# A change to a kernel

A Trainium2 kernel in raw Bass. Each change is traced through the code before it is run; then its result is given, and at the end why.

## The inputs

From the reference program:

~~~python
kernel_name = 'mk_recurrent_d1_jaxref_r8_88a42d'
~~~

The reference program's inputs, by name, type and shape:

~~~text
L0_attn_hidden_states: float32 [8, 512, 256]
L0_attn_Wq: float32 [256, 32, 64]
L0_attn_bq: float32 [32, 64]
L0_attn_Wk: float32 [256, 8, 64]
L0_attn_bk: float32 [8, 64]
L0_attn_Wv: float32 [256, 8, 64]
L0_attn_bv: float32 [8, 64]
L0_attn_Wo: float32 [32, 64, 256]
L0_attn_bo: float32 [256]
L0_attn_sinks: float32 [32]
L0_ffn_weight: float32 [256, 256]
L0_ffn_weight_scale: float32 []
L0_ffn_bias: float32 [256]
~~~

## The kernel

This version passes the check below. Parts that the changes do not touch are left out, as marked.

~~~python
from contextlib import ExitStack
import numpy as np
import concourse.bass as bass
import concourse.mybir as mybir
F32 = mybir.dt.float32
F32R = mybir.dt.float32r
BF16 = mybir.dt.bfloat16
U32 = mybir.dt.uint32
ALU = mybir.AluOpType
ACT = mybir.ActivationFunctionType
AX = mybir.AxisListType
P = 128
BATCH, SEQ, M = 8, 512, 256
HEADS, KV, D = 32, 8, 64
GROUP = HEADS // KV
TILES = SEQ // P
KT = M // P
HALF = D // 2
QUAD = P // HALF
QUADS = KV // QUAD
STEPS = BATCH * KV
NR = GROUP
DV = D + 1
V_SLOTS = KV + 1
W_K, W_V, W_Q = 0, QUADS * 2 * P, QUADS * 2 * P + KV * D
W_ALL = W_Q + KV * 2 * P
WINDOW = 128
WAVELENGTH = 150000.0
SCALE = D ** -0.25
LN_EPS = 1e-5
FP8_MAX, SCALE_EPS = 448.0, 1e-7
MASKED = -1e30
LOWEST = -3e38
EXPONENT_BITS = 0x7F800000
FP8_MIN_NORMAL = 2.0 ** -6
ROUND_TO_4_BITS = 1.5 * 2.0 ** 20
NP = 6
SIGMOID_LOWEST = -87.0
W_CHUNKS, O_CHUNKS = 3 * KT, 4
N_CHUNKS = W_CHUNKS + O_CHUNKS + 1
FFN_CHUNK = W_CHUNKS + 1
ROWS = (BATCH - 1) * TILES
CHUNK_ORDER = (0, 1, 2, 3, 6, 4, 7, 5, 8, 9, 10)
Q_IN = 16 * 2
K_HIGH_IN = 16 * 4
K_LOW_IN = 16 * 2
BLOCKS = [[k for k in (t - 1, t + 1, t) if 0 <= k < TILES] for t in range(TILES)]
FIRST = [sum(len(b) for b in BLOCKS[:t]) for t in range(TILES + 1)]
CUT = [sum(len(b) - 1 for b in BLOCKS[:t]) for t in range(TILES + 1)]
NB, NCUT = FIRST[-1], CUT[-1]
def upto(eng, sem, count):
    if count > 0:
        eng.wait_ge(sem, count)
def stand_apart(eng, passed):
    eng.sem_inc(passed, 1)
def back(step, q, n):
    return (step, q - n) if q >= n else (step - 1, q - n + TILES)
def high_count(n):
    return CHUNK_ORDER.index(n) + 1
def low_count(n):
    return CHUNK_ORDER.index(n) - KT + 1
def real(step):
    return 0 <= step < STEPS
def window(q):
    k0 = max(q - 1, 0)
    return k0, (min(q + 1, TILES - 1) - k0 + 1) * P
# ... lines 67 to 80 left out
def ffn_at(n, k, q):
    slots = ((5, 0), (6, 0)) if n == 0 else ((1, 0), (1, 2))
    return slots.index((k, q)) if 0 <= n < BATCH and (k, q) in slots else None
def heads_at(it, q):
    return (0, 2, 1, 3) if it >= 0 and q == 0 or it >= 0 and chunk_at(it // KV, it % KV, q) is not None else (0, 1, 2, 3)
def gated_window_attention(nc, x, w_all, b_q, b_k, b_v, w_o, b_o, sinks, w_ffn, w_scale, b_ffn, rope_cos, rope_sin,
# ... lines 87 to 90 left out
    with ExitStack() as ctx:
        def sb(name, shape, dt):
            return ctx.enter_context(nc.sbuf_tensor(name, shape, dt))
# ... lines 94 to 104 left out
        cos = sb("cos", [P, SEQ], F32)
        sin = sb("sin", [P, SEQ], F32)
# ... lines 107 to 113 left out
        x_res = sb("x_res", [P, TILES, M], F32)
        xq = sb("xq", [P, TILES, M], BF16)
# ... lines 116 to 133 left out
        q_even = sb("q_even", [P, SEQ], F32)
        ident_raw = q_even[:, 0:P]
        q_odd = sb("q_odd", [P, SEQ], F32)
        q_first = sb("q_first", [P, SEQ], F32)
        q_second = sb("q_second", [P, SEQ], F32)
        q_first_hi = sb("q_first_hi", [P, SEQ], F32)
        q_second_hi = sb("q_second_hi", [P, SEQ], F32)
# ... lines 141 to 144 left out
        qT_full = sb("qT_full", [P, 2, GROUP, SEQ], F32R)
# ... lines 146 to 150 left out
        neg_parts = sb("neg_parts", [P, 2, 2, NR], F32R)
        junk = sb("junk", [P, 2, 3 * P], BF16)
        row_max = sb("row_max", [P, 2, 2, GROUP], F32)
        sink_exp = sb("sink_exp", [P, 2, TILES, GROUP], F32)
        prob_all = sb("prob_all", [P, NP * GROUP * P], F32)
        prob = prob_all[:, :].rearrange("p (s n) -> p s n", s=NP)
        den = sb("den", [P, GROUP], F32)
        rden = sb("rden", [P, GROUP], F32)
        o_norm = sb("o_norm", [P, GROUP, D], F32)
        oT_hi = sb("oT_hi", [P, 2, KT * P], F32R)
        oT_lo = sb("oT_lo", [P, 2, KT * P], F32R)
        def bank(name):
            return ctx.enter_context(nc.psum_tensor(name, [P, 512], F32))
# ... lines 164 to 168 left out
        def sem(name):
            return ctx.enter_context(nc.semaphore(name))
# ... lines 171 to 176 left out
        s_w_lo_done = sem("w_lo_done")
# ... lines 178 to 180 left out
        s_row_bn = sem("row_bn")
        s_row_stat = sem("row_stat")
# ... lines 183 to 185 left out
        s_row_done = sem("row_done")
# ... lines 187 to 204 left out
        s_ffn_exp = sem("ffn_exp")
# ... lines 206 to 219 left out
        s_rope = sem("rope")
        s_first_hi = sem("first_hi")
        s_second_hi = sem("second_hi")
        s_first_lo = sem("first_lo")
        s_second_lo = sem("second_lo")
        s_qT_first_in = sem("qT_first_in")
        s_qT_second_in = sem("qT_second_in")
# ... lines 227 to 264 left out
        chunks += [(w_o[:, j * wide:(j + 1) * wide], wo_hi[:, j * wide:(j + 1) * wide],
                    wo_lo[:, j * wide:(j + 1) * wide]) for j in range(O_CHUNKS)]
        chunks.insert(FFN_CHUNK, (w_ffn, ffn_hi[:, :], ffn_lo[:, :]))
        spare = [prob_all[:, i * wide:(i + 1) * wide] for i in range(3)] + \
            [buf[:, :, :].rearrange("p t m -> p (t m)") for buf in (gate, x_res, ffn_e, x_late)]
        chunk_at_first = (0, 1, 2, 3, 6, 6, 2, 5, 6, 6, 4)
        x_at_first = (4, 0, 1, 3, 4, 3, 4)
        def raw(n):
            return spare[chunk_at_first[n]]
        def first_x(m):
            return spare[x_at_first[m - 1]].rearrange("p (t m) -> p t m", m=M)
        @block.sync
        def _(sp):
            def load_first_x(m):
                sp.dma_start(first_x(m), x_rows[m]).then_inc(first_x_in[m - 1], 16)
            def load_chunk(n):
                sp.dma_start(raw(n), chunks[n][0]).then_inc(chunk_in[n], 16)
            def keys_high_in(t):
                quad, r = t // QUAD, slice(t % QUAD, P, QUAD)
                sp.wait_ge(s_k_hi, 2 * quad + 2)
                upto(sp, s_score_pe, NB * (t - 2))
                upto(sp, s_kT_high_in, K_HIGH_IN * t)
                for row, part in ((0, k_first_hi), (HALF, k_second_hi), (D, k_first_hi), (D + HALF, k_second_hi)):
                    sp.dma_start(kT_high[row:row + HALF, t % 3, :].bitcast(F32), part[r, :]).then_inc(s_kT_high_in, 16)
            def keys_low_in(t):
                quad, r = t // QUAD, slice(t % QUAD, P, QUAD)
                sp.wait_ge(s_k_lo, 2 * quad + 2)
                upto(sp, s_score_pe, NB * (t - 2))
                upto(sp, s_kT_low_in, K_LOW_IN * t)
                for row, part in ((0, k_first), (HALF, k_second)):
                    sp.dma_start(kT_low[row:row + HALF, t % 3, :].bitcast(F32), part[r, :]).then_inc(s_kT_low_in, 16)
            def queries_in(a, second):
                row, low, high, ready, done = (HALF, q_second, q_second_hi, s_second_lo, s_qT_second_in) if second else \
                    (0, q_first, q_first_hi, s_first_lo, s_qT_first_in)
                upto(sp, s_score_pe, NB * (a - 1))
                sp.wait_ge(ready, a + 1)
                upto(sp, done, Q_IN * a)
                sp.dma_start(qT_full[row:row + HALF, a % 2, :, :].bitcast(F32), low[:, :]).then_inc(done, 16)
                sp.dma_start(qT_full[D + row:D + row + HALF, a % 2, :, :].bitcast(F32), high[:, :]).then_inc(done, 16)
            def first_queries_in():
                for row, part, ready, done in ((D, q_first_hi, s_first_hi, s_qT_first_in),
                                               (D + HALF, q_second_hi, s_second_hi, s_qT_second_in),
                                               (0, q_first, s_first_lo, s_qT_first_in),
                                               (HALF, q_second, s_second_lo, s_qT_second_in)):
                    sp.wait_ge(ready, 1)
                    sp.dma_start(qT_full[row:row + HALF, 0, :, :].bitcast(F32), part[:, :]).then_inc(done, 16)
            def highs_in(b):
                sp.wait_ge(s_qT_first_in, Q_IN * (b + 1))
                sp.wait_ge(s_qT_second_in, Q_IN * (b + 1))
                upto(sp, s_qT_high_in, 16 * b)
                sp.dma_start(qT_high[0:D, b % 2, :, :].bitcast(F32), qT_full[D:2 * D, b % 2, :, :].bitcast(F32)) \
                    .then_inc(s_qT_high_in, 16)
            def result(n, j):
                sp.wait_ge(s_fin_done, n * 2 + j + 1)
                sp.dma_start(out_t[n][:, 2 * j:2 * j + 2, :], x_res[:, 2 * j:2 * j + 2, :]).then_inc(s_out_put, 16)
            def step(it):
                n, k = it // KV, it % KV
                t, a, b = it + 2, it + 2, it + 1
                if real(b):
                    highs_in(b)
                if real(t) and t % QUAD:
                    keys_high_in(t)
                    keys_low_in(t)
                if real(t) and k == 2:
                    keys_high_in(t)
                    keys_low_in(t)
                if real(t) and k == 6:
                    keys_high_in(t)
                if it == 0:
                    sp.wait_ge(s_late_lo_done, low_count(4))
                    load_chunk(5)
                    sp.wait_ge(s_row_done, 4)
                    load_first_x(6)
                if it == 1:
                    sp.wait_ge(s_row_done, 5)
                    load_first_x(7)
                if it == 4:
                    sp.wait_ge(s_xq_done, 2)
                    sp.dma_start(x_in[:, :, :], x_t[1]).then_inc(s_x_got, 16)
                if real(a):
                    queries_in(a, False)
                    queries_in(a, True)
                if real(t) and k == 6:
                    keys_low_in(t)
                if k == 0 and n >= 1:
                    result(n - 1, 0)
                    result(n - 1, 1)
                if it == 0:
                    sp.wait_ge(s_late_lo_done, low_count(5))
                    load_chunk(8)
                if it == 1:
                    sp.wait_ge(s_late_lo_done, low_count(8))
                    load_chunk(9)
                if it == 2:
                    sp.wait_ge(s_row_done, 7)
                    load_chunk(10)
                if it == 6 or k == 4 and 1 <= n < BATCH:
                    if n == 0:
                        sp.wait_ge(s_late_lo_done, low_count(10))
                    else:
                        sp.wait_ge(s_out_put, 32 * n)
                    sp.dma_start(x_res[:, :, :], x_t[n]).then_inc(s_res_got, 16)
                if k == KV - 1 and 0 <= n < BATCH - 2:
                    sp.wait_ge(s_xq_done, 2 * n + 4)
                    sp.dma_start(x_in[:, :, :], x_t[n + 2]).then_inc(s_x_got, 16)
# ... lines 370 to 373 left out
            load_chunk(3)
            for dst, src in turns:
                sp.dma_start(dst, src).then_inc(s_turn_in, 16)
            load_first_x(1)
            for dst, src in consts:
                sp.dma_start(dst, src).then_inc(s_const_in, 16)
            sp.wait_ge(s_w_lo_done, 1)
            load_first_x(2)
            load_chunk(4)
            sp.wait_ge(s_late_lo_done, low_count(2))
            load_chunk(6)
            sp.wait_ge(s_w_lo_done, 2)
            load_first_x(3)
            load_chunk(FFN_CHUNK)
            sp.wait_ge(s_late_lo_done, low_count(3))
            load_first_x(4)
            keys_high_in(0)
            first_queries_in()
            keys_low_in(0)
            sp.wait_ge(s_row_done, 1)
            load_first_x(5)
            step(-1)
            for it in range(STEPS + 1):
                step(it)
            sp.wait_ge(s_out_put, 32 * BATCH)
        @block.gpsimd
        def _(pool):
            nc.gpsimd.memset(ident_raw, 0.0).then_inc(s_id_memset, 1)
            nc.gpsimd.memset(mask[:, :], 0.0).then_inc(s_id_memset, 1)
            nc.gpsimd.memset(eps_all[:, :], LN_EPS).then_inc(s_id_memset, 1)
            nc.gpsimd.memset(minus_half_all[:, :], -0.5).then_inc(s_id_memset, 1)
            nc.gpsimd.memset(v[:, :, :, :], 1.0).then_inc(s_id_memset, 1)
            pool.wait_ge(s_id_memset, 5)
            nc.gpsimd.affine_select(out=ident_raw, in_=ident_raw, compare_op=ALU.not_equal, fill=1.0, base=0,
                                    pattern=[[-1, P]], channel_multiplier=1).then_inc(s_id_ready, 1)
# ... lines 409 to 412 left out
            def rstd_of(i):
                pool.wait_ge(s_ln_stat, i + 1)
                nc.gpsimd.tensor_tensor(rstd[:, :], moments[:, :, 1], eps_all[:, 0:TILES], ALU.add).then_inc(s_ln_eps, 1)
                pool.wait_ge(s_ln_eps, i + 1)
                nc.gpsimd.tensor_tensor(rstd[:, :], rstd[:, :], minus_half_all[:, 0:TILES], ALU.pow).then_inc(s_ln_rstd, 1)
            def rows_rstd(first, last):
                pool.wait_ge(s_row_stat, last)
                i = slice((first - 1) * TILES, last * TILES)
                nc.gpsimd.tensor_tensor(x_rstd[:, i], x_moments[:, i, 1], eps_all[:, i], ALU.add).then_inc(s_row_eps, 1)
                pool.wait_ge(s_row_eps, 2 if first > 1 else 1)
                nc.gpsimd.tensor_tensor(x_rstd[:, i], x_rstd[:, i], minus_half_all[:, i], ALU.pow) \
                    .then_inc(s_row_rstd, 1)
            def chunk_low(n):
                pool.wait_ge(s_w_hi_done, high_count(n))
                _, hi, lo = chunks[n]
                nc.gpsimd.tensor_tensor(lo, raw(n), hi.bitcast(F32), ALU.subtract).then_inc(s_late_lo_done, 1)
            def turn_even(a):
                pool.wait_ge(s_even_done, a)
                upto(pool, s_qT_first_in, Q_IN * a)
                upto(pool, s_qT_second_in, Q_IN * a)
                nc.gpsimd.tensor_tensor(q_first[:, :], q_even[:, :], cos[:, :], ALU.mult).then_inc(s_rope, 1)
                nc.gpsimd.tensor_tensor(q_second[:, :], q_even[:, :], sin[:, :], ALU.mult).then_inc(s_rope, 1)
            def turn_odd(a):
                pool.wait_ge(s_odd_done, a)
                nc.gpsimd.tensor_tensor(q_second_hi[:, :], q_odd[:, :], sin[:, :], ALU.mult).then_inc(s_rope, 1)
                pool.wait_ge(s_rope, 6 * a + 3)
                nc.gpsimd.tensor_tensor(q_first[:, :], q_first[:, :], q_second_hi[:, :], ALU.subtract) \
                    .then_inc(s_rope, 1)
            def turn_rest(a):
                nc.gpsimd.tensor_tensor(q_odd[:, :], q_odd[:, :], cos[:, :], ALU.mult).then_inc(s_rope, 1)
                pool.wait_ge(s_rope, 6 * a + 5)
                nc.gpsimd.tensor_tensor(q_second[:, :], q_second[:, :], q_odd[:, :], ALU.add).then_inc(s_rope, 1)
            def first_sums():
                pool.wait_ge(s_rope, 3)
                nc.gpsimd.tensor_tensor(q_first[:, :], q_first[:, :], q_second_hi[:, :], ALU.subtract) \
                    .then_inc(s_rope, 1)
                pool.wait_ge(s_rope, 5)
                nc.gpsimd.tensor_tensor(q_second[:, :], q_second[:, :], q_odd[:, :], ALU.add).then_inc(s_rope, 1)
            def first_low(a):
                pool.wait_ge(s_first_hi, a + 1)
                nc.gpsimd.tensor_tensor(q_first[:, :], q_first[:, :], q_first_hi[:, :], ALU.subtract) \
                    .then_inc(s_first_lo, 1)
            def second_low(a):
                pool.wait_ge(s_second_hi, a + 1)
                nc.gpsimd.tensor_tensor(q_second[:, :], q_second[:, :], q_second_hi[:, :], ALU.subtract) \
                    .then_inc(s_second_lo, 1)
            def keys_sum(quad):
                pool.wait_ge(s_k_turned, 4 * quad + 4)
                nc.gpsimd.tensor_tensor(k_first[:, :], k_first[:, :], k_first_hi[:, :], ALU.subtract) \
                    .then_inc(s_k_summed, 1)
                nc.gpsimd.tensor_tensor(k_second[:, :], k_second[:, :], k_second_hi[:, :], ALU.add) \
                    .then_inc(s_k_summed, 1)
            def keys_low(quad):
                pool.wait_ge(s_k_hi, 2 * quad + 2)
                nc.gpsimd.tensor_tensor(k_first[:, :], k_first[:, :], k_first_hi[:, :], ALU.subtract) \
                    .then_inc(s_k_lo, 1)
                nc.gpsimd.tensor_tensor(k_second[:, :], k_second[:, :], k_second_hi[:, :], ALU.subtract) \
                    .then_inc(s_k_lo, 1)
            def finish(n, j):
                pool.wait_ge(s_gated, n * 2 + j + 1)
                pool.wait_ge(s_res_got, 16 * n + 16)
                nc.gpsimd.tensor_tensor(x_res[:, 2 * j:2 * j + 2, :], x_res[:, 2 * j:2 * j + 2, :],
                                        gate[:, 2 * j:2 * j + 2, :], ALU.add).then_inc(s_fin_done, 1)
            def cut(c, q):
                for n, k in enumerate(BLOCKS[q]):
                    if k == q:
                        continue
                    pool.wait_ge(s_exp_done, NB * c + FIRST[q] + n + 1)
                    sign = 1 if k > q else -1
                    pr = prob[:, q % 2 * 3 + n, :].rearrange("p (h n) -> p h n", h=GROUP)
# ... lines 483 to 486 left out
            def step(it):
                n, k = it // KV, it % KV
                a = it + 2
                quad = 2 * n + 1 + k // 4
                new_keys = k in (2, 6) and quad < BATCH * QUADS
                for q in range(TILES):
                    if (k, q) == (1, 2) and 1 <= n < BATCH - 1:
                        rstd_of(n + 1)
                    if it == 0 and q == 0:
                        chunk_low(4)
                    if it == 2 and q == 3:
                        rows_rstd(5, 7)
                    if real(it):
                        cut(it, q)
                    if q == 1 and real(a):
                        turn_even(a)
                        turn_odd(a)
                    if (k, q) in ((2, 0), (6, 2)) and new_keys:
                        keys_sum(quad)
                    if (k, q) == (2, 0) and new_keys:
                        keys_low(quad)
                    if q == 2 and real(a):
                        first_low(a)
                        turn_rest(a)
                    if q == 3 and real(a):
                        second_low(a)
                    if (k, q) == (6, 3) and new_keys:
                        keys_low(quad)
                    if k == 0 and n >= 1 and q == 3:
                        finish(n - 1, 0)
                        finish(n - 1, 1)
                    if it == 0 and q == 0:
                        chunk_low(FFN_CHUNK)
                    if it == 0 and q == 3:
                        chunk_low(5)
                    if it == 4 and q == 3:
                        rstd_of(1)
                    if it == 1 and q == 0:
                        rows_rstd(1, 4)
                    if it == 1 and q == 3:
                        chunk_low(8)
                    if it == 3 and q == 0:
                        chunk_low(9)
                    if it == 3 and q == 3:
                        chunk_low(10)
            rstd_of(0)
            chunk_low(2)
            chunk_low(3)
            keys_sum(0)
            first_sums()
            first_low(0)
            second_low(0)
            keys_low(0)
            chunk_low(6)
            turn_even(1)
            turn_odd(1)
            turn_rest(1)
            first_low(1)
            second_low(1)
            for it in range(STEPS + 1):
                step(it)
        @block.scalar
        def _(act):
            def chunk_high(n):
                act.wait_ge(chunk_in[n], 16)
                if n == FFN_CHUNK:
                    act.wait_ge(s_const_in, 16 * len(consts))
                    nc.scalar.activation(raw(n), raw(n), ACT.Copy, scale=scale_w[:, 0:1]).then_inc(s_w_scaled, 1)
                    act.wait_ge(s_w_scaled, 1)
                nc.scalar.activation(chunks[n][1], raw(n), ACT.Copy).then_inc(s_w_hi_done, 1)
            act.wait_ge(s_id_ready, 3)
            nc.scalar.activation(ident_b[:, :], ident_raw, ACT.Copy).then_inc(s_id_ready, 1)
            nc.scalar.activation(ident_r[:, :], ident_raw, ACT.Copy).then_inc(s_id_ready, 1)
            def x_high(m, k):
                act.wait_ge(s_xT_pe, m * KT + k + 1)
                nc.scalar.activation(xT_hi[:, k, :], ring[2 - k][:, :], ACT.Copy).then_inc(s_xT_hi_done, 1)
            def xq_turned(m, k):
                act.wait_ge(s_xqT_pe, m * KT + k + 1)
                nc.scalar.activation(xqT[:, k, :], ring[2 - k][:, :], ACT.Copy).then_inc(s_xqT_done, 1)
            def scale_x(m):
                act.wait_ge(s_inv_ready, 1)
                act.wait_ge(s_xn_done, m + 1)
                act.wait_ge(s_xT_pe, m * KT + KT)
                nc.scalar.activation(x_in[:, :, :], x_in[:, :, :], ACT.Copy, scale=inv_scale[:, 0:1]) \
                    .then_inc(s_x_scaled, 1)
            def ffn_exp(n, j):
                act.wait_ge(s_ffn_clamped, n * 2 + j + 1)
                e = ffn_e if n else ffn_e_first
                nc.scalar.activation(e[:, :, :], e[:, :, :], ACT.Exp, scale=-1.0) \
                    .then_inc(s_ffn_exp, 1)
            def exps(c, q, n):
                act.wait_ge(s_score_pe, NB * c + FIRST[q] + n + 1)
                nc.scalar.activation(prob[:, q % 2 * 3 + n, :], score[(FIRST[q] + n) % 2][:, :], ACT.Exp) \
                    .then_inc(s_exp_done, 1)
            def even_out(a):
                act.wait_ge(s_q_pe, 2 * a + 1)
                act.wait_ge(s_rope, 6 * (a - 1) + 2)
                nc.scalar.activation(q_even[:, :], ring[1][:, :], ACT.Identity,
                                     bias=q_bias[:, a % KV * 2:a % KV * 2 + 1]).then_inc(s_even_done, 1)
            def odd_out(a):
                act.wait_ge(s_q_pe, 2 * a + 2)
                upto(act, s_rope, 6 * a)
                nc.scalar.activation(q_odd[:, :], ring[1][:, :], ACT.Identity,
                                     bias=q_bias[:, a % KV * 2 + 1:a % KV * 2 + 2]).then_inc(s_odd_done, 1)
            def first_high(a):
                act.wait_ge(s_rope, 6 * a + (4 if a else 5))
                nc.scalar.activation(q_first_hi[:, :].bitcast(F32R), q_first[:, :], ACT.Copy).then_inc(s_first_hi, 1)
            def second_high(a):
                act.wait_ge(s_rope, 6 * a + 6)
                nc.scalar.activation(q_second_hi[:, :].bitcast(F32R), q_second[:, :], ACT.Copy) \
                    .then_inc(s_second_hi, 1)
            def keys_first_high(quad):
                act.wait_ge(s_k_summed, 2 * quad + 2)
                nc.scalar.activation(k_first_hi[:, :].bitcast(F32R), k_first[:, :], ACT.Copy).then_inc(s_k_hi, 1)
            def keys_second_high(quad):
                nc.scalar.activation(k_second_hi[:, :].bitcast(F32R), k_second[:, :], ACT.Copy).then_inc(s_k_hi, 1)
            def max_rows(s, pair):
                act.wait_ge(s_max_turned_pe, 2 * s + pair + 1)
                for h in range(GROUP):
                    last = nc.scalar.activation(qT_high[D:D + NR, s % 2, h, pair * 2 * P:(pair + 1) * 2 * P],
                                                ring[2][0:NR, 0:2 * P], ACT.Copy, scale=ident[0:NR, h:h + 1])
                last.then_inc(s_max_rows_done, 1)
            def sinks_out(s, pair):
                act.wait_ge(s_neg_done, 2 * s + pair + 1)
                for h in range(GROUP):
                    col = s % KV * GROUP + h
                    last = nc.scalar.activation(sink_exp[:, s % 2, 2 * pair:2 * pair + 2, h],
                                                neg_parts[:, pair, :, h].bitcast(F32), ACT.Exp,
                                                bias=sink[:, col:col + 1])
                last.then_inc(s_sink_done, 1)
            def negated(s, pair):
                act.wait_ge(s_max_done, TILES * GROUP * s + 2 * GROUP * (pair + 1))
                upto(act, s_max_turned_pe, 2 * s + pair - 1)
                nc.scalar.activation(neg_parts[:, pair, :, :], row_max[:, pair, :, :], ACT.Copy, scale=-1.0) \
                    .then_inc(s_neg_done, 1)
            def o_high(c, q):
                act.wait_ge(s_oT_pe, TILES * c + q + 1)
                nc.scalar.activation(oT_hi[:, q % 2, :], ring[2][:, 0:KT * P], ACT.Copy).then_inc(s_oT_hi_done, 1)
            def step(it):
                n, k = it // KV, it % KV
                a, b = it + 2, it + 1
                quad = 2 * n + 1 + k // 4
                for q in range(TILES):
                    other = chunk_at(n, k, q)
                    if it == 0 and q == 0:
                        act.wait_ge(s_late_lo_done, low_count(6))
                        act.wait_ge(s_row_done, 3)
                    if q == 0 and real(a):
                        even_out(a)
# ... lines 636 to 654 left out
                    if q == 1 and real(it):
                        sinks_out(it, 1)
                    if q == 3 and real(b):
                        sinks_out(b, 0)
                    if real(back(it, q, 2)[0]):
                        o_high(*back(it, q, 2))
                    if q == (1 if it < 0 else 2) and real(a):
                        first_high(a)
                    if q == 0 and real(it):
                        negated(it, 1)
                    if q == 2 and real(b):
                        negated(b, 0)
                    if it == -1 and q == 2:
                        second_high(a)
                    if (k, q) in ((2, 0), (6, 2)) and quad < BATCH * QUADS:
                        keys_first_high(quad)
                        keys_second_high(quad)
                    if it == -1 and q == 0:
                        chunk_high(6)
                        chunk_high(4)
                        chunk_high(FFN_CHUNK)
                    if it == 0 and q == 3:
                        chunk_high(5)
                    if it == 1 and q == 2:
                        chunk_high(8)
                    if it == 2 and q == 3:
                        chunk_high(9)
                    if it == 3 and q == 2:
                        chunk_high(10)
                    if it == 3 and q == 0:
                        scale_x(0)
                    if it in (5, 6) and q == (1 if it == 5 else 3):
                        ffn_exp(0, it - 5)
                    if (k, q) in ((2, 2), (4, 2)) and 1 <= n < BATCH:
                        ffn_exp(n, k // 2 - 1)
                    if (k, q) == (6, 0) and 1 <= n + 1 < BATCH:
                        scale_x(n + 1)
            chunk_high(0)
            chunk_high(1)
# ... lines 694 to 704 left out
        def _(dve):
            def statistics(buf, tiles):
                for t in tiles:
                    nc.vector.bn_stats(stats[:, t, :], buf[:, t, :]).then_inc(s_ln_bn, 1)
            def moments_of(i):
                upto(dve, s_xn_done, i)
                for t in range(TILES):
                    dve.wait_ge(s_ln_bn, TILES * i + t + 1)
                    stand_apart(dve, s_dve_passed)
                    last = nc.vector.bn_aggr(moments[:, t, :], stats[:, t, :])
                last.then_inc(s_ln_stat, 1)
            def normalise(i, buf, tiles):
                dve.wait_ge(s_ln_rstd, i + 1)
                for t in tiles:
                    last = nc.vector.tensor_scalar(buf[:, t, :], buf[:, t, :], moments[:, t, 0:1], rstd[:, t:t + 1],
                                                   ALU.subtract, ALU.mult)
                if TILES - 1 in tiles:
                    last.then_inc(s_xn_done, 1)
# ... lines 723 to 736 left out
            def survey_max(m):
                i = (m - 1) * TILES
                nc.vector.tensor_reduce(x_ends[:, i:i + TILES], first_x(m), AX.X, ALU.max)
            def survey_min(m):
                i = ROWS + (m - 1) * TILES
                nc.vector.tensor_reduce(x_ends[:, i:i + TILES], first_x(m), AX.X, ALU.min).then_inc(s_row_done, 1)
            def widest_first():
                nc.vector.tensor_reduce(x_ends[:, 2 * ROWS:], x_in[:, :, :], AX.XY, ALU.max,
                                        apply_absolute_value=True).then_inc(s_row_self, 1)
# ... lines 746 to 757 left out
            def chunk_low(n):
                dve.wait_ge(s_w_hi_done, high_count(n))
                _, hi, lo = chunks[n]
                nc.vector.tensor_tensor(lo, raw(n), hi.bitcast(F32), ALU.subtract).then_inc(s_w_lo_done, 1)
# ... lines 762 to 771 left out
            def quantise(m, j):
                val, big = x_in[:, 2 * j:2 * j + 2, :], ffn_e[:, :, :]
                dve.wait_ge(s_quant_self, 6 * m + 3 * j + 2)
                nc.vector.tensor_tensor(val, val, big, ALU.add).then_inc(s_quant_self, 1)
            def quantised(m, j):
                val, big = x_in[:, 2 * j:2 * j + 2, :], ffn_e[:, :, :]
                dve.wait_ge(s_quant_self, 6 * m + 3 * j + 3)
                upto(dve, s_xqT_pe, KT * m)
                nc.vector.tensor_tensor(xq[:, 2 * j:2 * j + 2, :], val, big, ALU.subtract).then_inc(s_xq_done, 1)
            def x_low(m, k):
                dve.wait_ge(s_xT_hi_done, KT * m + k + 1)
                nc.vector.tensor_tensor(xT_lo[:, k, :], ring[2 - k][:, :], xT_hi[:, k, :].bitcast(F32),
                                        ALU.subtract).then_inc(s_xT_lo_done, 1)
# ... lines 785 to 791 left out
            def ffn_clamp(n, j):
                dve.wait_ge(s_ffn_z, n * 2 + (2 if n else j + 1))
                dve.wait_ge(s_xq_done, n * 2 + 2)
                upto(dve, s_gate_done, n * 2 + j)
                e = ffn_e if n else ffn_e_first
                nc.vector.tensor_scalar(e[:, :, :], gate[:, 2 * j:2 * j + 2, :], SIGMOID_LOWEST, None,
                                        ALU.max).then_inc(s_ffn_clamped, 1)
            def ffn_one_more(n, j):
                dve.wait_ge(s_ffn_exp, n * 2 + j + 1)
                e = ffn_e if n else ffn_e_first
                nc.vector.tensor_scalar(e[:, :, :], e[:, :, :], 1.0, None, ALU.add).then_inc(s_ffn_sum, 1)
            def ffn_invert(n, j, part):
                if part == 0:
                    dve.wait_ge(s_ffn_sum, n * 2 + j + 1)
                e = (ffn_e if n else ffn_e_first)[:, part // 2, part % 2 * P:(part % 2 + 1) * P]
                nc.vector.reciprocal(e, e).then_inc(s_ffn_inverse, 1)
            def ffn_gate(n, j):
                dve.wait_ge(s_ffn_inverse, n * 8 + j * 4 + 4)
                pair = gate[:, 2 * j:2 * j + 2, :]
                e = ffn_e if n else ffn_e_first
                nc.vector.tensor_tensor(pair, pair, e[:, :, :], ALU.mult).then_inc(s_gate_done, 1)
            def gated(n, j):
                if j == 0:
                    dve.wait_ge(s_gate_done, n * 2 + 2)
                else:
                    dve.wait_ge(s_gated, n * 2 + 1)
                dve.wait_ge(s_wo_pe, (n + 1) * TILES * KV - TILES + 2 + 2 * j)
                pair = gate[:, 2 * j:2 * j + 2, :]
                sums = ffn_e[:, :, :]
                nc.vector.tensor_tensor(sums, acc[j][:, :].rearrange("p (t m) -> p t m", t=2),
                                        out_bias[:, :].rearrange("p (a m) -> p a m", a=1).broadcast_to([P, 2, M]),
                                        ALU.add).then_inc(s_fin_read, 1)
                dve.wait_ge(s_fin_read, n * 2 + j + 1)
                nc.vector.tensor_tensor(pair, sums, pair, ALU.mult).then_inc(s_gated, 1)
# ... lines 826 to 838 left out
            def first_queries_turn(odd):
                dve.wait_ge(s_q_pe, odd + 1)
                parts = ((q_second_hi, sin), (q_odd, cos)) if odd else ((q_first, cos), (q_second, sin))
                for dst, turn in parts:
                    nc.vector.scalar_tensor_tensor(dst[:, :], score[odd][:, :], q_bias[:, odd:odd + 1], turn[:, :],
                                                   ALU.add, ALU.mult).then_inc(s_rope, 1)
# ... lines 845 to 877 left out
            def o_low(c, q):
                dve.wait_ge(s_oT_hi_done, TILES * c + q + 1)
                nc.vector.tensor_tensor(oT_lo[:, q % 2, :], ring[2][:, 0:KT * P], oT_hi[:, q % 2, :].bitcast(F32),
                                        ALU.subtract).then_inc(s_oT_lo_done, 1)
# ... lines 882 to 889 left out
            def scale_out():
                dve.wait_ge(s_scale_pe, 1)
                nc.vector.tensor_copy(inv_scale[:, :], ring[2][:, 0:1]).then_inc(s_inv_ready, 1)
            def beside(it, n, k, q):
# ... lines 894 to 898 left out
                if n == 0:
# ... lines 900 to 941 left out
                    elif (k, q) == (4, 3):
                        dve.wait_ge(s_x_got, 32)
                        statistics(x_in, range(TILES))
                        moments_of(1)
                    elif k == 5 and q < 2:
                        normalise(1, x_in, (2 * q, 2 * q + 1))
                    if (k, q) == (5, 1):
                        ffn_clamp(0, 0)
                    elif (k, q) == (5, 2):
                        ffn_one_more(0, 0)
                    elif (k, q) == (5, 3):
                        ffn_invert(0, 0, 0)
                    elif (k, q) in ((6, 0), (6, 1), (6, 2)):
                        ffn_invert(0, 0, q + 1)
                    elif (k, q) == (6, 3):
                        ffn_gate(0, 0)
                        ffn_clamp(0, 1)
                    elif (k, q) == (7, 1):
                        ffn_one_more(0, 1)
                        ffn_invert(0, 1, 0)
                    elif k == 7 and q > 1:
                        ffn_invert(0, 1, q - 1)
                if it == KV and q == 0:
                    ffn_invert(0, 1, 3)
                if it == KV and q == 1:
                    ffn_gate(0, 1)
                if (k, q) in ((0, 2), (0, 3)) and n >= 1:
                    gated(n - 1, q - 2)
                if (k, q) in ((1, 0), (1, 1)) and 1 <= n and m < BATCH:
                    if q == 0:
                        dve.wait_ge(s_x_got, 16 * (m + 1))
# ... lines 973 to 1004 left out
            def step(it):
                n, k = it // KV, it % KV
                b = it + 1
                for q in range(TILES):
                    other = chunk_at(n, k, q)
                    r, tile = back(it + 1, q, 1)
                    order = heads_at(it, q)
                    first = (k, q) == (KV - 1, 1) and it >= 0 and other is not None
                    if first:
                        values(other[1], other[2])
                    if real(r):
                        maximum(r, tile, 0, order)
                    early = order[1] == 2 and (it, q) != (0, 0)
                    if early:
                        beside(it, n, k, q)
                    if other is not None and it >= 0 and not first:
                        if other[0] == "k":
                            keys_turn(other[1], other[2])
                        elif other[0] == "v":
                            values(other[1], other[2])
                        elif other[0] == "x":
                            x_low(other[1], 0)
                            x_low(other[1], 1)
                    if real(r):
                        maximum(r, tile, order[1], order)
                        maximum(r, tile, order[2], order)
                        if (it, q) == (3, 0):
                            scale_out()
                        if order[1] == 1:
                            maximum(r, tile, 3, order)
                    if not early and (it, q) != (0, 0):
                        beside(it, n, k, q)
                    if real(r) and order[1] == 2 and q == 3:
                        maximum(r, tile, 3, order)
                    if real(back(it, q, 2)[0]):
                        o_low(*back(it, q, 2))
                    if real(r) and order[1] == 2 and q < 3:
                        maximum(r, tile, 3, order)
                    if (it, q) == (0, 0):
                        beside(it, n, k, q)
                    if real(back(it, q, 1)[0]):
                        normalised(*back(it, q, 1))
# ... lines 1047 to 1074 left out
            def turn_x(m, k):
                for t in range(TILES):
                    last = nc.tensor.transpose(ring[2 - k][:, t * P:(t + 1) * P], x_in[:, t, k * P:(k + 1) * P],
                                               ident[:, :])
                last.then_inc(s_xT_pe, 1)
            def turn_xq(m, k):
                for t in range(TILES):
                    last = nc.tensor.matmul(ring[2 - k][:, t * P:(t + 1) * P], xq[:, t, k * P:(k + 1) * P],
                                            ident_b[:, :], start=True, stop=True)
                last.then_inc(s_xqT_pe, 1)
# ... lines 1085 to 1110 left out
            def turn_over(count):
                for _ in range(count):
                    nc.tensor.matmul(acc[1][:, :], ident_r[:, :], xT_hi[:, 0, :], start=True, stop=True)
            def warm(count):
                for _ in range(count):
                    nc.tensor.matmul(acc[1][:, 0:P], ident_r[:, :], ident_r[:, :], start=True, stop=True)
# ... lines 1117 to 1223 left out
            def largest():
                pe.wait_ge(s_amax_done, 1)
                nc.tensor.transpose(ring[2][0:1, 0:P], amax[:, :], ident[:, :]).then_inc(s_amax_pe, 1)
            def scale_over():
                pe.wait_ge(s_amax_self, 3)
                nc.tensor.matmul(ring[2][:, 0:1], ones, scale_row[:, 2:3], start=True, stop=True) \
                    .then_inc(s_scale_pe, 1)
# ... lines 1231 to 1248 left out
                    def ring2_free():
                        if real(c3[0]):
                            pe.wait_ge(s_oT_lo_done, TILES * c3[0] + c3[1] + 1)
                    def row(h):
                        if real(r):
                            score_rows(r, tile, h, it, q, heads_at(it, q))
                            if it < 0:
                                turn_over(1)
                    def weighed(h):
                        if real(c1[0]):
                            weigh(*c1, h)
                    def maxima_turn():
                        if q == 1 and real(it):
                            ring2_free()
                            turn_max(it, 1)
                        if q == 3 and real(b):
                            ring2_free()
                            turn_max(b, 0)
# ... lines 1267 to 1300 left out
                    def third():
                        if real(it) and len(BLOCKS[q]) > 2:
                            scores(it, q, 2)
# ... lines 1304 to 1369 left out
def kernel(L0_attn_hidden_states, L0_attn_Wq, L0_attn_bq, L0_attn_Wk, L0_attn_bk, L0_attn_Wv, L0_attn_bv, L0_attn_Wo,
# ... lines 1371 to 1373 left out
    def host(a):
        return np.asarray(a)
# ... lines 1376 to 1386 left out
    cos = np.repeat((np.cos(freqs) * np.float32(SCALE)).T, QUAD, axis=0)
    sin = np.repeat((np.sin(freqs) * np.float32(SCALE)).T, QUAD, axis=0)
# ... lines 1389 to 1394 left out
    args = [nc.dram_tensor(n, a.shape, mybir.dt.from_np(a.dtype), kind="ExternalInput").ap()
            for n, a in arrays.items()]
    out = nc.dram_tensor("out", (BATCH, SEQ, M), F32, kind="ExternalOutput").ap()
# ... lines 1398 to 1401 left out
~~~

## The check

Each version is built for the chip and then run in the instruction-level simulator with its race detector on. The run must end, and the outputs must be finite and agree with the reference within bounds. A version can fail by a data race, a semaphore race, a deadlock, NaN or inf, wrong values, a read of memory that it has not written, or a refusal by the build. The simulator fills memory that was never written with NaN and refuses most reads of bytes that still belong to an earlier tile.

## Change 1, to the kernel above

~~~diff
--- before.py
+++ after.py
@@ -154,6 +154,12 @@
         sink_exp = sb("sink_exp", [P, 2, TILES, GROUP], F32)
         prob_all = sb("prob_all", [P, NP * GROUP * P], F32)
         prob = prob_all[:, :].rearrange("p (s n) -> p s n", s=NP)
+        first_parts = (q_first[:, :], q_second[:, :], q_first_hi[:, :], q_second_hi[:, :])
+        x_res_flat = x_res[:, :, :].rearrange("p t m -> p (t m)")
+        twin_parts = (x_res_flat[:, 0:SEQ], x_res_flat[:, SEQ:2 * SEQ], prob[:, 2, :],
+                      xq[:, :, :].rearrange("p t m -> p (t m)").bitcast(F32))
+        def q_parts(a):
+            return twin_parts if a == 1 else first_parts
         den = sb("den", [P, GROUP], F32)
         rden = sb("rden", [P, GROUP], F32)
         o_norm = sb("o_norm", [P, GROUP, D], F32)
@@ -268,7 +274,7 @@
         spare = [prob_all[:, i * wide:(i + 1) * wide] for i in range(3)] + \
             [buf[:, :, :].rearrange("p t m -> p (t m)") for buf in (gate, x_res, ffn_e, x_late)]
         chunk_at_first = (0, 1, 2, 3, 6, 6, 2, 5, 6, 6, 4)
-        x_at_first = (4, 0, 1, 3, 4, 3, 4)
+        x_at_first = (4, 1, 0, 3, 4, 3, 4)
         def raw(n):
             return spare[chunk_at_first[n]]
         def first_x(m):
@@ -294,20 +300,23 @@
                 for row, part in ((0, k_first), (HALF, k_second)):
                     sp.dma_start(kT_low[row:row + HALF, t % 3, :].bitcast(F32), part[r, :]).then_inc(s_kT_low_in, 16)
             def queries_in(a, second):
-                row, low, high, ready, done = (HALF, q_second, q_second_hi, s_second_lo, s_qT_second_in) if second else \
-                    (0, q_first, q_first_hi, s_first_lo, s_qT_first_in)
+                first, second_part, first_hi, second_hi = q_parts(a)
+                row, low, high, ready, done = (HALF, second_part, second_hi, s_second_lo, s_qT_second_in) if second else \
+                    (0, first, first_hi, s_first_lo, s_qT_first_in)
                 upto(sp, s_score_pe, NB * (a - 1))
                 sp.wait_ge(ready, a + 1)
                 upto(sp, done, Q_IN * a)
-                sp.dma_start(qT_full[row:row + HALF, a % 2, :, :].bitcast(F32), low[:, :]).then_inc(done, 16)
-                sp.dma_start(qT_full[D + row:D + row + HALF, a % 2, :, :].bitcast(F32), high[:, :]).then_inc(done, 16)
-            def first_queries_in():
-                for row, part, ready, done in ((D, q_first_hi, s_first_hi, s_qT_first_in),
-                                               (D + HALF, q_second_hi, s_second_hi, s_qT_second_in),
-                                               (0, q_first, s_first_lo, s_qT_first_in),
-                                               (HALF, q_second, s_second_lo, s_qT_second_in)):
-                    sp.wait_ge(ready, 1)
-                    sp.dma_start(qT_full[row:row + HALF, 0, :, :].bitcast(F32), part[:, :]).then_inc(done, 16)
+                sp.dma_start(qT_full[row:row + HALF, a % 2, :, :].bitcast(F32), low).then_inc(done, 16)
+                sp.dma_start(qT_full[D + row:D + row + HALF, a % 2, :, :].bitcast(F32), high).then_inc(done, 16)
+            def first_queries_in(a):
+                first, second, first_hi, second_hi = q_parts(a)
+                for row, part, ready, done in ((D, first_hi, s_first_hi, s_qT_first_in),
+                                               (D + HALF, second_hi, s_second_hi, s_qT_second_in),
+                                               (0, first, s_first_lo, s_qT_first_in),
+                                               (HALF, second, s_second_lo, s_qT_second_in)):
+                    sp.wait_ge(ready, a + 1)
+                    upto(sp, done, Q_IN * a)
+                    sp.dma_start(qT_full[row:row + HALF, a, :, :].bitcast(F32), part).then_inc(done, 16)
             def highs_in(b):
                 sp.wait_ge(s_qT_first_in, Q_IN * (b + 1))
                 sp.wait_ge(s_qT_second_in, Q_IN * (b + 1))
@@ -331,6 +340,7 @@
                 if real(t) and k == 6:
                     keys_high_in(t)
                 if it == 0:
+                    load_first_x(5)
                     sp.wait_ge(s_late_lo_done, low_count(4))
                     load_chunk(5)
                     sp.wait_ge(s_row_done, 4)
@@ -341,7 +351,9 @@
                 if it == 4:
                     sp.wait_ge(s_xq_done, 2)
                     sp.dma_start(x_in[:, :, :], x_t[1]).then_inc(s_x_got, 16)
-                if real(a):
+                if a == 1:
+                    first_queries_in(a)
+                elif real(a):
                     queries_in(a, False)
                     queries_in(a, True)
                 if real(t) and k == 6:
@@ -377,7 +389,7 @@
             load_first_x(1)
             for dst, src in consts:
                 sp.dma_start(dst, src).then_inc(s_const_in, 16)
-            sp.wait_ge(s_w_lo_done, 1)
+            sp.wait_ge(s_w_lo_done, 2)
             load_first_x(2)
             load_chunk(4)
             sp.wait_ge(s_late_lo_done, low_count(2))
@@ -388,10 +400,8 @@
             sp.wait_ge(s_late_lo_done, low_count(3))
             load_first_x(4)
             keys_high_in(0)
-            first_queries_in()
+            first_queries_in(0)
             keys_low_in(0)
-            sp.wait_ge(s_row_done, 1)
-            load_first_x(5)
             step(-1)
             for it in range(STEPS + 1):
                 step(it)
@@ -428,20 +438,26 @@
                 nc.gpsimd.tensor_tensor(lo, raw(n), hi.bitcast(F32), ALU.subtract).then_inc(s_late_lo_done, 1)
             def turn_even(a):
                 pool.wait_ge(s_even_done, a)
-                upto(pool, s_qT_first_in, Q_IN * a)
-                upto(pool, s_qT_second_in, Q_IN * a)
-                nc.gpsimd.tensor_tensor(q_first[:, :], q_even[:, :], cos[:, :], ALU.mult).then_inc(s_rope, 1)
-                nc.gpsimd.tensor_tensor(q_second[:, :], q_even[:, :], sin[:, :], ALU.mult).then_inc(s_rope, 1)
+                if a == 1:
+                    pool.wait_ge(s_row_done, 1)
+                    pool.wait_ge(s_w_lo_done, KT)
+                else:
+                    pool.wait_ge(s_qT_first_in, Q_IN * a)
+                    pool.wait_ge(s_qT_second_in, Q_IN * a)
+                first, second, _, _ = q_parts(a)
+                nc.gpsimd.tensor_tensor(first, q_even[:, :], cos[:, :], ALU.mult).then_inc(s_rope, 1)
+                nc.gpsimd.tensor_tensor(second, q_even[:, :], sin[:, :], ALU.mult).then_inc(s_rope, 1)
             def turn_odd(a):
                 pool.wait_ge(s_odd_done, a)
-                nc.gpsimd.tensor_tensor(q_second_hi[:, :], q_odd[:, :], sin[:, :], ALU.mult).then_inc(s_rope, 1)
+                first, _, _, second_hi = q_parts(a)
+                nc.gpsimd.tensor_tensor(second_hi, q_odd[:, :], sin[:, :], ALU.mult).then_inc(s_rope, 1)
                 pool.wait_ge(s_rope, 6 * a + 3)
-                nc.gpsimd.tensor_tensor(q_first[:, :], q_first[:, :], q_second_hi[:, :], ALU.subtract) \
-                    .then_inc(s_rope, 1)
+                nc.gpsimd.tensor_tensor(first, first, second_hi, ALU.subtract).then_inc(s_rope, 1)
             def turn_rest(a):
                 nc.gpsimd.tensor_tensor(q_odd[:, :], q_odd[:, :], cos[:, :], ALU.mult).then_inc(s_rope, 1)
                 pool.wait_ge(s_rope, 6 * a + 5)
-                nc.gpsimd.tensor_tensor(q_second[:, :], q_second[:, :], q_odd[:, :], ALU.add).then_inc(s_rope, 1)
+                second = q_parts(a)[1]
+                nc.gpsimd.tensor_tensor(second, second, q_odd[:, :], ALU.add).then_inc(s_rope, 1)
             def first_sums():
                 pool.wait_ge(s_rope, 3)
                 nc.gpsimd.tensor_tensor(q_first[:, :], q_first[:, :], q_second_hi[:, :], ALU.subtract) \
@@ -450,12 +466,12 @@
                 nc.gpsimd.tensor_tensor(q_second[:, :], q_second[:, :], q_odd[:, :], ALU.add).then_inc(s_rope, 1)
             def first_low(a):
                 pool.wait_ge(s_first_hi, a + 1)
-                nc.gpsimd.tensor_tensor(q_first[:, :], q_first[:, :], q_first_hi[:, :], ALU.subtract) \
-                    .then_inc(s_first_lo, 1)
+                first, _, first_hi, _ = q_parts(a)
+                nc.gpsimd.tensor_tensor(first, first, first_hi, ALU.subtract).then_inc(s_first_lo, 1)
             def second_low(a):
                 pool.wait_ge(s_second_hi, a + 1)
-                nc.gpsimd.tensor_tensor(q_second[:, :], q_second[:, :], q_second_hi[:, :], ALU.subtract) \
-                    .then_inc(s_second_lo, 1)
+                _, second, _, second_hi = q_parts(a)
+                nc.gpsimd.tensor_tensor(second, second, second_hi, ALU.subtract).then_inc(s_second_lo, 1)
             def keys_sum(quad):
                 pool.wait_ge(s_k_turned, 4 * quad + 4)
                 nc.gpsimd.tensor_tensor(k_first[:, :], k_first[:, :], k_first_hi[:, :], ALU.subtract) \
@@ -537,12 +553,12 @@
             first_low(0)
             second_low(0)
             keys_low(0)
-            chunk_low(6)
             turn_even(1)
             turn_odd(1)
             turn_rest(1)
             first_low(1)
             second_low(1)
+            chunk_low(6)
             for it in range(STEPS + 1):
                 step(it)
         @block.scalar
@@ -590,10 +606,12 @@
                                      bias=q_bias[:, a % KV * 2 + 1:a % KV * 2 + 2]).then_inc(s_odd_done, 1)
             def first_high(a):
                 act.wait_ge(s_rope, 6 * a + (4 if a else 5))
-                nc.scalar.activation(q_first_hi[:, :].bitcast(F32R), q_first[:, :], ACT.Copy).then_inc(s_first_hi, 1)
+                if a == 1:
+                    act.wait_ge(s_row_done, 2)
+                nc.scalar.activation(q_parts(a)[2].bitcast(F32R), q_parts(a)[0], ACT.Copy).then_inc(s_first_hi, 1)
             def second_high(a):
                 act.wait_ge(s_rope, 6 * a + 6)
-                nc.scalar.activation(q_second_hi[:, :].bitcast(F32R), q_second[:, :], ACT.Copy) \
+                nc.scalar.activation(q_parts(a)[3].bitcast(F32R), q_parts(a)[1], ACT.Copy) \
                     .then_inc(s_second_hi, 1)
             def keys_first_high(quad):
                 act.wait_ge(s_k_summed, 2 * quad + 2)
@@ -658,14 +676,12 @@
                         sinks_out(b, 0)
                     if real(back(it, q, 2)[0]):
                         o_high(*back(it, q, 2))
-                    if q == (1 if it < 0 else 2) and real(a):
+                    if q == 2 and it >= 0 and real(a):
                         first_high(a)
                     if q == 0 and real(it):
                         negated(it, 1)
                     if q == 2 and real(b):
                         negated(b, 0)
-                    if it == -1 and q == 2:
-                        second_high(a)
                     if (k, q) in ((2, 0), (6, 2)) and quad < BATCH * QUADS:
                         keys_first_high(quad)
                         keys_second_high(quad)
@@ -673,6 +689,8 @@
                         chunk_high(6)
                         chunk_high(4)
                         chunk_high(FFN_CHUNK)
+                        first_high(a)
+                        second_high(a)
                     if it == 0 and q == 3:
                         chunk_high(5)
                     if it == 1 and q == 2:
@@ -683,8 +701,8 @@
                         chunk_high(10)
                     if it == 3 and q == 0:
                         scale_x(0)
-                    if it in (5, 6) and q == (1 if it == 5 else 3):
-                        ffn_exp(0, it - 5)
+                    if (it, q) in ((5, 2), (7, 1)):
+                        ffn_exp(0, it // 7)
                     if (k, q) in ((2, 2), (4, 2)) and 1 <= n < BATCH:
                         ffn_exp(n, k // 2 - 1)
                     if (k, q) == (6, 0) and 1 <= n + 1 < BATCH:
@@ -945,25 +963,24 @@
                         moments_of(1)
                     elif k == 5 and q < 2:
                         normalise(1, x_in, (2 * q, 2 * q + 1))
-                    if (k, q) == (5, 1):
+                    if (k, q) == (5, 2):
                         ffn_clamp(0, 0)
-                    elif (k, q) == (5, 2):
+                    elif (k, q) == (5, 3):
                         ffn_one_more(0, 0)
-                    elif (k, q) == (5, 3):
-                        ffn_invert(0, 0, 0)
-                    elif (k, q) in ((6, 0), (6, 1), (6, 2)):
-                        ffn_invert(0, 0, q + 1)
-                    elif (k, q) == (6, 3):
+                    elif k == 6:
+                        ffn_invert(0, 0, q)
+                    elif (k, q) == (7, 1):
                         ffn_gate(0, 0)
                         ffn_clamp(0, 1)
-                    elif (k, q) == (7, 1):
+                    elif (k, q) == (7, 2):
                         ffn_one_more(0, 1)
+                    elif (k, q) == (7, 3):
                         ffn_invert(0, 1, 0)
-                    elif k == 7 and q > 1:
-                        ffn_invert(0, 1, q - 1)
                 if it == KV and q == 0:
+                    ffn_invert(0, 1, 1)
+                    ffn_invert(0, 1, 2)
+                if it == KV and q == 1:
                     ffn_invert(0, 1, 3)
-                if it == KV and q == 1:
                     ffn_gate(0, 1)
                 if (k, q) in ((0, 2), (0, 3)) and n >= 1:
                     gated(n - 1, q - 2)
~~~

### Trace

1. The hunks, in order.
 - `q_parts(a)` gives `twin_parts` for a == 1: `x_res` columns 0:512 and 512:1024, `prob[:, 2, :]`, and `xq` as 512 F32.
 - `x_at_first`: x2 goes to spare[1], x3 to spare[0].
 - `queries_in`, `first_queries_in(a)`: sources from `q_parts`; a == 1 uses the four-DMA form, into `qT_full` slot 1.
 - Sync: `load_first_x(5)` moves into step(0) and loses its `s_row_done` 1 wait; x2 waits `s_w_lo_done` 2.
 - Pool: `turn_even(1)` waits `s_row_done` 1 and `s_w_lo_done` 2 in place of the DMA waits; `chunk_low(6)` moves behind `second_low(1)`.
 - ACT: `first_high(1)` also waits `s_row_done` 2; both highs for a = 1 move to the end of (-1, 0); `ffn_exp(0, j)` at (5,2) and (7,1).
 - DVE: the batch 0 FFN pieces shift later.

2. Shapes. `x_res` is 4 x 256 = 1024 F32, so two 512 halves. `prob` slot 2 is `prob_all` columns 1024:1536. `xq` is 1024 BF16 = 2048 bytes = 512 F32. Each is [128, 512], like `q_first`. Pool touches only SBUF. The DMA moves 128 x 512 = 65536 elements into 32 x 4 x 512 = 65536. No tensor is added, so space does not grow.

3. Does x2 in spare[1] overwrite chunk 1? Chunk 1 sits in spare[1] (columns 1024:2048), and its last reader is DVE `chunk_low`, counted in `s_w_lo_done`. `sp.wait_ge(s_w_lo_done, 2)` precedes the load. x3 in spare[0] is issued later, behind the same count, which covers chunk 0. Closed.

4. Twin halves in `x_res`. x1 lies there. `survey_min(1)` increments `s_row_done` to 1, with `survey_max(1)` before it on DVE's in-order queue, and `turn_even(1)` waits for that. The statistics in `survey_spread` are left out; the removed x5 load relied on the same count before overwriting `x_res`, so the new first writer has the guard of the old one.

5. Slot 2 as `first_hi`. It lies inside spare[1], holding chunk 1 and then x2. `first_high(1)` waits `s_row_done` 2; x2's load itself followed `s_w_lo_done` 2. Both earlier tenants are gone. The x3 region, columns 0:1024, does not touch slot 2.

6. `xq` as `second_hi`. Printed writers are `quantised`, printed readers `turn_xq`; quantising follows `scale_x(0)` at it = 3. `turn_odd(1)` writes it during the prologue, before either. Another alias of `xq` in the omitted declarations cannot be ruled out.

7. Pool without the DMA waits for a = 1: could it overwrite sources of the a = 0 DMAs? It no longer writes `q_first`, `q_second` or `q_second_hi` there. It does write `q_odd`; `odd_out(1)` waits `s_rope` 6, the last read of `q_odd` for a = 0. `turn_even(2)` waits 64 on both DMA semaphores, covering the a = 0 and a = 1 sources.

8. Counting `s_rope`: a = 0 ends at 6. `turn_even(1)` gives 7, 8; `turn_odd(1)` gives 9, waits 9, gives 10; `turn_rest(1)` gives 11, waits 11, gives 12. `first_high(1)` waits 10, `second_high(1)` waits 12. `first_low(1)` waits `s_first_hi` 2 before writing in place. Exact.

9. DMA counts. a = 0 puts 32 on each of `s_qT_first_in` and `s_qT_second_in`. For a = 1, `upto(sp, done, Q_IN * a)` waits 32 before the first DMA on each semaphore, so a = 0 increments cannot mix with a = 1's. Totals are 64. The full count means the data landed.

10. x5 over the twin in `x_res`. In step(0), b = 1, so `highs_in(1)` waits 64 on both semaphores before `load_first_x(5)`. The DMAs reading `x_res` are complete, and Pool's in-place subtractions preceded them through `s_first_lo` and `s_second_lo`. The lost `s_row_done` 1 is implied by `turn_even(1)`. Ordered.

11. When is slot 2 next overwritten? (0,0) has two blocks: slots 0, 1. (0,1) uses 3, 4, 5. (0,2) has three: slots 0, 1, 2, so `exps(0, 2, 2)` writes it, after `s_score_pe` 8. Is the a = 1 DMA read finished? At (0,1), `back(1, 1, 1)` = (1, 0), so PE handles row scores of step 1, whose queries need `highs_in(1)` or `qT_full` slot 1, both behind `s_qT_first_in` 64. PE runs in order, so score (0,2,2) follows. The exact wait in `score_rows` is left out, but without those landed queries the rows would have no input.

12. Deadlock around ACT at (-1, 0). `chunk_high(6)` needs low count 1 for its load, `chunk_high(4)` and `chunk_high(7)` need loads behind `s_w_lo_done` 2; none needs `chunk_low(6)`. `first_high(1)` needs `s_rope` 10, hence `s_odd_done` 1, hence `odd_out(1)` earlier in ACT's program. Its call is among the omitted lines. If it stood at (-1, 1), ACT would block for ever. Evidence: the earlier code ran `first_high(1)` at q = 1 and `second_high(1)` at q = 2, against q = 2 for later steps, so the startup step runs one turn early, which suggests `odd_out(1)` at q = 0. Not proven.

13. `s_row_done` 2 for `first_high(1)`: x2 is issued in Sync's prologue after a DVE count independent of it. Sync's blocking `first_queries_in(1)` comes after `highs_in(0)` and keys for t = 1, so step 0's rows proceed. x5 in step(0) waits for Pool and ACT work, and through it for `s_row_done` 1 and 2, which do not need x5. DVE waiting early for x5 closes no printed cycle.

14. `chunk_low(6)` last in the prologue: Pool's low order remains 2, 3, 6, 4, 7, matching `low_count` 1 to 5. ACT at (0,0) waits 3; Pool reaches it after `second_high(1)`, already issued. No cycle.

15. FFN shift. Clamp at (5,2), exp at ACT (5,2), add at (5,3), inverts 0 to 3 over k = 6, gate and clamp(0,1) at (7,1). `ffn_exp(0, 5 // 7)` is j = 0 and `7 // 7` is j = 1. Inverts: one at (7,3), two at (8,0), one at (8,1), then `ffn_gate(0, 1)` waits 8 with 8 issued. `gated(0, 0)` at (8,2) waits gate count 2. ACT's (7,1) `ffn_exp` follows its `o_high`; DVE's clamp needs no later ACT work. The final gate stays at (8,1).

16. Weighing. No printed line yields a race, miscount or bad shape. The riskiest access is `first_high(1)` into `prob[:, 2, :]`: entry closed by `act.wait_ge(s_row_done, 2)`, exit by the 64 counts behind the step 1 rows. The residual risks are the unseen place of `odd_out(1)` (a deadlock) and an unseen use of `xq`. The forecast is that the version passes.

Verdict before the run: it passes the check (chance of passing: 75 in 100).

### Result

The version passed the check. It also gave the right result on a Trainium2 chip.

## Why change 1 passed

A near version failed with a data race:

~~~text
RaceCondition: Single-core race (core 0)
WRITE(prob_all) without proper synchronization with prior op READ(prob_all) which is DVE instruction #52, but this WRITE is only synchronized with DVE instructions through #35.
Prior Instruction I-8589 : DVE BNStats wait:S[row_stat]>=2 out=[dt.float32@stats_set:[[24, 128], [1, 6]]] in=[dt.float32@prob_all_set+1024:[[3072, 128], [1, 256]]]  update:S[row_bn]++1
Current Instruction I-4235 : ACT Activation wait:S[rope]>=10 out=[dt.float32r@prob_all_set+1024:[[3072, 128], [1, 512]]] in=[dt.float32@x_res_set:[[1024, 128], [1, 512]], 0, 1, 0] func=ActivationFunctionType.Copy  update:S[first_hi]++1
~~~

From that version to this one:

~~~diff
--- before.py
+++ after.py
@@ -275,5 +275,5 @@
             [buf[:, :, :].rearrange("p t m -> p (t m)") for buf in (gate, x_res, ffn_e, x_late)]
         chunk_at_first = (0, 1, 2, 3, 6, 6, 2, 5, 6, 6, 4)
-        x_at_first = (4, 0, 1, 3, 4, 3, 4)
+        x_at_first = (4, 1, 0, 3, 4, 3, 4)
         def raw(n):
             return spare[chunk_at_first[n]]
@@ -390,5 +390,5 @@
             for dst, src in consts:
                 sp.dma_start(dst, src).then_inc(s_const_in, 16)
-            sp.wait_ge(s_w_lo_done, 1)
+            sp.wait_ge(s_w_lo_done, 2)
             load_first_x(2)
             load_chunk(4)
@@ -607,4 +607,6 @@
             def first_high(a):
                 act.wait_ge(s_rope, 6 * a + (4 if a else 5))
+                if a == 1:
+                    act.wait_ge(s_row_done, 2)
                 nc.scalar.activation(q_parts(a)[2].bitcast(F32R), q_parts(a)[0], ACT.Copy).then_inc(s_first_hi, 1)
             def second_high(a):
~~~

The riskiest access is the ACT write of `q_first_hi`'s twin, `prob[:, 2, :]`, elements 1024:1536 of `prob_all`. A first-read x buffer lies there too, and DVE reads it for statistics. The rule comes from the code and the message: a write by one engine needs a wait whose count covers another engine's last read of the old contents.

In the near version `x_at_first` put x3 in spare[1], starting at element 1024. The message shows the DVE BNStats at `prob_all_set+1024`, 256 wide, waiting `S[row_stat]>=2`, which fits x3. The ACT Copy waited only `S[rope]>=10`; its knowledge of DVE ended at #35, while the read was #52.

The passing version gives spare[1] to x2, which DVE surveys sooner. It adds `act.wait_ge(s_row_done, 2)`, which `survey_min(2)` meets. x3 now sits in elements 0:1024, outside the twin. Since x2 replaces chunk 1, Sync's wait rises from `s_w_lo_done` 1 to 2, so both early chunk reads are over. Without that rise the load could overwrite chunk 1 under its DVE reader (not run). The order of x2's BNStats before `survey_min(2)` is in left-out lines; the clean race detector run agrees with it. The two twins in `x_res`, which x1 fills whole, are guarded by `pool.wait_ge(s_row_done, 1)`.

The trace in hindsight. The forecast was right. Step 5 decided it, with step 3 for the load and step 11 for the exit from slot 2. The counts recompute: `first_high(1)` waits 10, `second_high(1)` 12, `exps(0, 2, 2)` waits 8, DMA totals 64. Step 5 is thin: it names no statistics read of x2, the kind of read that the near message shows for x3. Step 4 admits the same gap for x1. Steps 6, 11 and 12 rested on left-out lines, and step 12 guessed where `odd_out(1)` stands. The clean run settles those doubts: no deadlock at (-1, 0), no race on `xq`, none on slot 2.

To carry over. When a change parks a new value in part of a buffer that start-up data also uses, list each earlier tenant of exactly those elements and its last reader on every engine. Then check that the new writer waits for a count which is reached only after the read.
